# A change to a kernel

A Trainium2 kernel in raw Bass. Each change is traced through the code before it is run; then its result is given, and at the end why.

## The inputs

From the reference program:

~~~python
kernel_name = 'mk_flamingo_gated_d1_seqx_r4_42acc5'
~~~

The reference program's inputs, by name, type and shape:

~~~text
x: float32 [4, 512, 512]
ctx_1024: float32 [4, 512, 256]
g_xattn: float32 [1]
g_ffn: float32 [1]
L0_xattn_in_proj_w: float32 [512, 256]
L0_xattn_conv_w: float32 [512, 1, 4]
L0_xattn_conv_b: float32 [512]
L0_xattn_x_proj_w: float32 [48, 512]
L0_xattn_dt_proj_w: float32 [512, 16]
L0_xattn_dt_proj_b: float32 [512]
L0_xattn_A_log: float32 [512, 16]
L0_xattn_D: float32 [512]
L0_ffn_w_gate: float32 [2048, 512]
L0_ffn_w_up: float32 [2048, 512]
L0_ffn_w_down: float32 [512, 2048]
~~~

## The kernel

This version passes the check below. Parts that the changes do not touch are left out, as marked.

~~~python
from contextlib import ExitStack
import concourse.bass as bass
from concourse import mybir
F32 = mybir.dt.float32
BF16 = mybir.dt.bfloat16
FP8 = mybir.dt.float8e4
ALU = mybir.AluOpType
ACT = mybir.ActivationFunctionType
AX = mybir.AxisListType.X
P = 128
BATCH, L, D = 4, 512, 512
DC = 256
NS = 16
RANK = 16
TAPS = 4
F = 2048
NT = D // P
UNITS = BATCH * NT
KC = DC // P
NPROJ = RANK + 2 * NS
GW = 256
FC = F // GW
FK = F // P
WCH = 2048
NW = D * F // P // WCH
LN_EPS, RMS_EPS, Q_EPS = 1e-5, 1e-6, 1e-5
MAGIC = 1.5 * 2.0 ** 23
CH = 2
NCH = NS // CH
NDB = 4
NPR = 4
DK = 3
DPARTS = -(-FK // DK)
HR = FK // 4
VE, RR, NMR, M2, REC, XS, SS, MSQ, RH, F1, M3, REC2, FAC, MH = range(14)
CS, CC, OSC = (14, 15), (16, 17), (18, 19)
LEAD = 32
class Chain:
    def __init__(self, eng, sem, base, lead=0, apart=None):
        self.eng, self.sem, self.at, self.apart = eng, sem, base + lead, apart
    def do(self, ins):
        ins.then_inc(self.sem, 1)
        self.at = self.at + 1
    def settle(self):
        self.eng.wait_ge(self.sem, self.at)
        if self.apart is not None and not isinstance(self.at, int):
            self.apart(self.eng)
    def step(self, ins):
        self.do(ins)
        self.settle()
def build(nc, x, ctxT, g_x, g_f, w_in, w_conv, b_conv, w_xp, w_dt, b_dt, a_log, d_skip, w_gate, w_up, w_down,
          b_rows, out):
    with ExitStack() as stack:
        def sb(name, shape, dt=F32):
            return stack.enter_context(nc.sbuf_tensor(name, shape, dt))
        def ps(name, shape, dt=F32):
            return stack.enter_context(nc.psum_tensor(name, shape, dt))
        def sem(name):
            return stack.enter_context(nc.semaphore(name))
        dt_all = sb("dt_all", [P, UNITS, L])
        x1 = dt_all[:, :, :].rearrange("p s (t c) -> p s t c", t=NT)
        u2_all = sb("u2_all", [P, UNITS, L])
        wq_gu = sb("wq_gu", [P, NT, FC, 2, GW], FP8)
        wq_dn = sb("wq_dn", [P, FK, D], FP8)
        ident = sb("ident", [P, P])
        ident_b = sb("ident_b", [P, P], BF16)
        ones = sb("ones", [P, P])
        neg_half = sb("neg_half", [P, UNITS])
        a_raw = sb("a_raw", [P, NT, NS])
        a_neg = sb("a_neg", [P, UNITS, NS])
        d_raw = sb("d_raw", [P, NT])
        d_half = sb("d_half", [P, UNITS])
        g_raw = sb("g_raw", [P, 2])
        tgate = sb("tgate", [P, 2])
# ... lines 75 to 79 left out
        k_out = sb("k_out", [P, 1])
        z_mv = sb("z_mv", [P, UNITS, 2])
        z_rstd = sb("z_rstd", [P, UNITS])
        z_nmr = sb("z_nmr", [P, UNITS])
        xdT = sb("xdT", [P, BATCH, NT, NPROJ])
        c_cur = sb("c_cur", [P, NT, NS])
        zn = sb("zn", [P, L])
        zt = sb("zt", [P, L])
        szT = sb("szT", [P, NT * P])
        st_x = sb("st_x", [P, UNITS, 6])
        w_xp_sb = sb("w_xp_sb", [P, NT, NPROJ])
        w_cv = sb("w_cv", [P, NT, TAPS])
# ... lines 92 to 95 left out
        def carve(area, at, cols, dt=F32):
            v = area[:, at:at + cols]
            return v if dt == F32 else v.bitcast(dt)
        h_main = carve(area_f, 0, F)
        hqT = [carve(area_f, 2048 + 1024 * i, F // 2, BF16).rearrange("p (k t) -> p k t", t=P) for i in range(2)]
# ... lines 101 to 105 left out
        mv = carve(area_f, 6664, 2)
        sm = carve(area_f, 6672, 32)
        sq_out = carve(area_f, 6704, F // 2, BF16)
        h_late = carve(area_s, 0, F)
        def h_of(t):
            return h_main if not isinstance(t, int) or t < UNITS - NT or t % 2 else h_late
        db = [carve(area_s, 1024 * i, 1024).rearrange("p (n l) -> p n l", n=CH) for i in range(NDB)]
        h_st = [carve(area_s, 4096 + L * i, L) for i in range(2)]
# ... lines 114 to 128 left out
        d_buf = [carve(area_s, L * (NT + i), L) for i in range(NT)]
        pA = ps("pA", [P, 2, 512])
        pC = ps("pC", [P, 2, 512])
        pY = ps("pY", [P, 512])
        pG = [ps("pG0", [P, 512]), ps("pG1", [P, 512])]
        pT = ps("pT", [P, 512])
        px = [pA[:, 0, :], pA[:, 1, :], pC[:, 0, :], pC[:, 1, :]]
        pv = [pG[0][:, :], pG[1][:, :], pA[:, 0, :], pA[:, 1, :]]
        names = """tick c_small c_ctx0 c_ctx c_x c_w c_bst c_g0 c_g1 c_g2
                   k_const k_acc k_tap k_conv k_th k_u k_px k_xdp k_xd k_tr k_xdT k_v k_av k_e k_ln k_d1 k_mx k_c k_dt
                   k_st k_zs k_a
                   k_abs k_ws k_wm k_p1 k_p2 k_p3
                   d_xz0 d_xz1 d_xr0 d_xr1 d_bbc0 d_bbc1 d_bbc2 d_bbc3 d_out0 d_out1
                   s_ccur s_exp s_dbu s_scan s_mul s_cb s_ytr s_du s_skip s_zn s_zt s_sz s_szp s_szT s_y s_x1
                   f_bn f_rr f_nm f_xn f_xs f_xm f_xqp f_xqT f_gu f_t f_a f_h f_sq f_mh f_rh f_hs f_hm
                   f_hqp f_hqT f_dn f_o""".split()
        S = {n: sem(n) for n in names}
        prime_by = {
            "sp": "c_bst d_out0 d_out1",
            "pe": "s_cb s_ytr s_szp k_tr f_dn",
            "gp": "s_dbu s_x1 s_sz k_conv",
            "act": "s_zn s_szT f_hqT k_xd k_xdT",
            "dve": "k_tap k_u k_mx k_dt s_scan s_mul s_y f_h f_o f_nm f_hs",
        }
        primed = " ".join(prime_by.values()).split()
        block = stack.enter_context(nc.Block())
        def alone(eng):
            eng.sem_inc(S["tick"], 1)
        def w(eng, name, value):
            if isinstance(value, int) and value <= 0:
                return
            eng.wait_ge(S[name], value + (LEAD if name in primed else 0))
            if not isinstance(value, int) and eng is nc.gpsimd:
                alone(eng)
        def prime(eng, text):
            for name in text.split():
                eng.sem_inc(S[name], LEAD)
        def chain(eng, name, base):
            return Chain(eng, S[name], base, LEAD if name in primed else 0)
        def inc(ins, name):
            ins.then_inc(S[name], 1)
        def phase1_done(eng):
            w(eng, "k_dt", UNITS)
            w(eng, "c_bst", 16 * BATCH)
        def ternary(m, c):
            return wq_gu[:, c, :, m, :] if m < 2 else wq_dn[:, NT * c:NT * c + NT, :]
        def as_ternary(m, v):
            return v.rearrange("p (c f) -> p c f", f=GW if m < 2 else D)
        def raw(m, c):
            return stage[m][:, c * WCH:(c + 1) * WCH] if isinstance(c, int) else stage[m][:, bass.ds(c * WCH, WCH)]
        abs_out = wq_dn[:, 0:2 * NT, :].rearrange("p k d -> p (k d)").bitcast(BF16)
        W_STEPS = {
# ... lines 181 to 185 left out
        for s, c in [(0, c) for c in range(NW)]:
            W_STEPS[0].setdefault(6 + 2 * c, []).append(("p2", (1, c)))
            W_STEPS[3].setdefault(3 + 2 * c, []).append(("p2", (2, c)))
        GATE_SLOT = {"pe": {c: 9 + c for c in range(FC)}, "act": {c: 10 + c for c in range(FC - 2)},
                     "dve": {c: 11 + c for c in range(FC - 2)}}
        LATE_GATES = {FC - 2: 0, FC - 1: 0}
        def gate_bank(c):
            return pG[(c + 1) % 2]
        def merged(s, slots, tables):
            steps = {}
            for t in tables:
                for n, fs in t.items():
                    steps.setdefault(n, []).extend(fs)
            if isinstance(s, int):
                for n, fs in W_STEPS.get(s, {}).items():
                    for name, arg in fs:
                        if name in slots:
                            steps.setdefault(n, []).append(lambda f=slots[name], a=arg: f(a))
            return steps
        @block.sync
        def _(sp):
            prime(sp, prime_by["sp"])
            for b in range(BATCH):
                sp.dma_start(ctx_sb[:, :, b, :], ctxT[b].rearrange("(k p) l -> p k l", p=P)).then_inc(S["c_ctx0" if b == 0 else "c_ctx"], 16)
                if b == 0:
                    sp.dma_start(w_in_sb, w_in.rearrange("(k p) e -> p k e", p=P)).then_inc(S["c_small"], 16)
                    sp.dma_start(w_cv[:, :, :], w_conv).then_inc(S["c_small"], 16)
                    sp.dma_start(b_cv[:, :], b_conv).then_inc(S["c_small"], 16)
            sp.dma_start(stage[0].rearrange("p (k f) -> p k f", k=NT), w_gate.rearrange("(k p) f -> p k f", p=P)).then_inc(S["c_g0"], 16)
            one = lambda v: v.rearrange("(a n) -> a n", a=1)
            for dst, src in ((w_xp_sb[:, :, :], w_xp.rearrange("(t p) n -> p t n", p=P)), (w_dt_sb[0:RANK, :], w_dt),
                             (w_dt_sb[RANK:RANK + 1, :], one(b_dt)), (a_raw[:, :, :], a_log), (d_raw[:, :], d_skip),
# ... lines 218 to 221 left out
            def store_b(b):
                w(sp, "k_xd", 2 * b + 2)
                sp.dma_start(at(b_rows, b), xd[RANK:RANK + NS, :]).then_inc(S["c_bst"], 16)
            def at(t, b):
                return t[b] if isinstance(b, int) else t[bass.ds(b, 1)].rearrange("a l d -> (a l) d")
            def load_unit(r, k):
                s = NT * r + k
                w(sp, "s_zn", s - 1)
                w(sp, "s_x1", s - 1)
                xb, t, j = at(x, r), k % NT, k % 2
                sp.dma_start(xz[j], xb[t * P:(t + 1) * P, :]).then_inc(S[f"d_xz{j}"], 16)
                sp.dma_start(xr[j].rearrange("p (t c) -> p t c", t=NT),
                             xb[:, t * P:(t + 1) * P].rearrange("(t p) c -> p t c", p=P)).then_inc(S[f"d_xr{j}"], 16)
            def load_b(r):
                for q in range(4):
                    if not (isinstance(r, int) and r == 0):
                        w(sp, "s_dbu", (r * NT - 1) * NCH + 2 * q + 2)
                    sp.dma_start(b_bc[:, 4 * q:4 * q + 4, :], at(b_rows, r)[4 * q:4 * q + 4, :].partition_broadcast(P)).then_inc(S[f"d_bbc{q}"], 16)
            def store(r, k):
                t = NT * r + k
                if isinstance(t, int) and t < 0:
                    return
                while k < 0:
                    r, k = r - 1, k + NT
                w(sp, "f_o", t + 1)
                sp.dma_start(at(out, r)[k * P:(k + 1) * P, :], o_buf[k % 2]).then_inc(S[f"d_out{k % 2}"], 16)
            def span(r):
                for k in range(-1, NT - 1):
                    load_unit(r, k + 1)
                    if k == -1:
                        load_b(r)
                    store(r, k - 6)
# ... lines 254 to 256 left out
            load_b(0)
            w(sp, "k_u", UNITS)
            load_unit(0, 0)
            load_unit(0, 1)
# ... lines 261 to 272 left out
            for j in range(2):
                w(sp, f"d_out{j}", 16 * UNITS // 2)
        @block.tensor
        def _(pe):
# ... lines 277 to 280 left out
            def project(b):
                for t in range(NT):
                    w(pe, "k_tap", 4 * (2 * b + t // 2) - 4)
                    for k in range(KC):
                        mm = pe.matmul(px[t], w_in_sb[:, k, t * P:(t + 1) * P], _row(ctx_sb[:, k, :, :], b),
                                       start=(k == 0), stop=(k == KC - 1))
                    inc(mm, "k_px")
# ... lines 288 to 291 left out
            def w_total(m):
                w(pe, "k_abs", NW * m + NW)
                bank = (pC[:, 0, :], pG[1][:, :], pG[0][:, :])[m]
                inc(pe.matmul(bank[:, 0:NW], ones[:, :], w_sum[:, NW * m:NW * m + NW], start=True, stop=True), "k_ws")
            w_total(0)
            w(pe, "c_w", 7 * 16)
            with pe.Fori(0, BATCH) as b:
# ... lines 299 to 304 left out
                for k in range(NT):
                    mm = pe.transpose(pT[:, k * NPROJ:(k + 1) * NPROJ], xd[0:NPROJ, k * P:(k + 1) * P], ident[0:NPROJ, 0:NPROJ])
                inc(mm, "k_tr")
                for t in range(NT):
# ... lines 309 to 313 left out
            def c_bcast(s, n):
                if n == 0:
                    w(pe, "s_ccur", s + 1)
                w(pe, "s_mul", s * NS + n - 1)
                for k in range(NT):
                    mm = pe.transpose(pC[:, n % 2, k * P:(k + 1) * P], c_cur[:, k, n:n + 1].to_broadcast([P, P]), ident[:, :])
                inc(mm, "s_cb")
            def y_sum(n, src):
                for k in range(NT):
                    mm = pe.matmul(pY[:, k * P:(k + 1) * P], src[:, k * P:(k + 1) * P], ident[:, :], is_transpose=True,
                                   start=(n == 0 and k == 0), stop=(n == NS and k == NT - 1), skip_group_check=True)
                inc(mm, "s_ytr")
            def z_transpose(s, done):
                w(pe, "s_sz", s + 1)
                w(pe, "f_o", done)
                for i, src in enumerate((zt, zn)):
                    for k in range(NT):
                        mm = pe.matmul(pT[:, k * P:(k + 1) * P], src[:, k * P:(k + 1) * P], ident[:, :], is_transpose=True,
                                       start=(i == 0 and k == 0), stop=(i == 1 and k == NT - 1), skip_group_check=True)
                inc(mm, "s_szp")
            def norm(t, j, bank, at, before):
                def xq_tr():
                    w(pe, "f_xm", t + 1)
                    for name, value in before:
                        w(pe, name, value)
                    for k in range(NT):
                        mm = pe.transpose(bank[:, k * P:(k + 1) * P], xn[:, k * P:(k + 1) * P], ident[:, :])
                    inc(mm, "f_xqp")
                return {at: [xq_tr]}
            def gates(t, j, slots, shared):
                def gate_up(c):
                    if c == 0:
                        w(pe, "f_xqT", t + 1)
                    if shared and c < 2:
                        w(pe, "f_hqT", HR * t - 1 + c)
                    w(pe, "f_h", FC * t + c - 1)
                    alone(pe)
                    for k in range(NT):
                        mm = pe.matmul(gate_bank(c)[:, :], xqT[j][:, k, :], wq_gu[:, k, c, :, :].rearrange("p m f -> p (m f)"),
                                       start=(k == 0), stop=(k == NT - 1))
                    inc(mm, "f_gu")
                return {slot: [lambda c=c: gate_up(c)] for c, slot in slots.items()}
            def round_h(t, j, banks, slots, shared):
                def hq_tr(r):
                    if r == 0:
                        w(pe, "f_hm", t + 1)
                    if r == 1 and shared:
                        w(pe, "f_xqT", t + 2)
                    w(pe, "f_hqT", HR * t + r - len(banks) + 1)
                    for k in range(4):
                        mm = pe.transpose(banks[r % len(banks)][:, k * P:(k + 1) * P], h_of(t)[:, (4 * r + k) * P:(4 * r + k + 1) * P],
                                          ident[:, :])
                    inc(mm, "f_hqp")
                return _at((slots[r], lambda r=r: hq_tr(r)) for r in range(HR))
            def down_out(t, j, before):
                def down(part):
                    if part == 0:
                        w(pe, "f_hqT", HR * t + HR)
                        w(pe, "f_o", t)
                        for name, value in before:
                            w(pe, name, value)
                        alone(pe)
                    for k in range(part * DK, min(part * DK + DK, FK)):
                        mm = pe.matmul(pT[:, :], hqT[j][:, k, :], wq_dn[:, k, :], start=(k == 0), stop=(k == FK - 1))
                    if part == DPARTS - 1:
                        inc(mm, "f_dn")
                return {part: [lambda part=part: down(part)] for part in range(DPARTS)}
            def unit(s, j, t1, t2, t3):
                tables = [{8: [lambda: z_transpose(s, 0 if t3 is None else t3 + 1)]}]
                if t3 is not None:
                    tables.append(down_out(t3, j, [("s_szT", s)]))
                if t1 is not None:
                    tables.append(norm(t1, j, pG[0], 5, [("f_h", FC * t1)]))
                if t2 is not None:
                    tables.append(round_h(t2, 1 - j, (pG[1], pG[0]), (5, 7, 7, 9), True))
                if t1 is not None:
                    tables.append(gates(t1, j, GATE_SLOT["pe"], True))
                steps = merged(s, {"sum": w_total}, tables)
                for n in range(NS + 1):
                    if n < NS:
                        c_bcast(s, n)
                    if n >= 1:
                        if n == 1:
                            w(pe, "s_y", s)
                        w(pe, "s_mul", s * NS + n)
                        y_sum(n - 1, p_st[(n - 1) % NPR])
                    for f in steps.get(n, []):
                        f()
                w(pe, "s_skip", s + 1)
                y_sum(NS, du_skip)
            _units(pe, unit)
            _flush(lambda t, j: norm(t, j, pT[:, :], 8, [("s_szT", UNITS), ("f_o", t - 2)]),
                   lambda t, j: gates(t, j, {c: c for c in range(FC)}, False),
                   lambda t, j: round_h(t, j, [pA[:, 0, :], pA[:, 1, :], pC[:, 0, :], pC[:, 1, :]], (4, 5, 6, 7), False),
                   lambda t, j: down_out(t, j, [("s_szT", UNITS), ("f_xqT", min(t + 3, UNITS))]))
        @block.gpsimd
        def _(gp):
            prime(gp, prime_by["gp"])
            inc(gp.memset(ident[:, :], 0.0), "k_const")
            inc(gp.memset(ones[:, :], 1.0), "k_const")
            inc(gp.memset(neg_half[:, :], -0.5), "k_const")
            w(gp, "k_const", 3)
            inc(gp.affine_select(out=ident[:, :], in_=ident[:, :], compare_op=ALU.not_equal, fill=1.0, base=0,
                                 pattern=[[-1, P]], channel_multiplier=1), "k_const")
            w(gp, "k_const", 4)
            inc(gp.tensor_copy(ident_b[:, :], ident[:, :]), "k_const")
            inc(gp.memset(dtl[0:32, :], 1.0), "k_const")
            with gp.Fori(0, BATCH) as b:
                for t in range(NT):
                    w(gp, "k_tap", 4 * (2 * b + t // 2) + 3 + t % 2)
                    w(gp, "k_acc", 2 * (b * NT + t) + 2)
                    inc(gp.tensor_tensor(xc[t][:, 1:L], xc[t][:, 1:L], xb[t][:, 1:L], ALU.add), "k_conv")
            with gp.Fori(0, BATCH) as b:
                for t in range(NT):
                    i = b * NT + t
                    w(gp, "k_d1", i + 1)
                    inc(gp.tensor_tensor(d_buf[t], _row(dt_all, i), d_buf[t], ALU.subtract), "k_c")
            w(gp, "k_st", 2 * UNITS)
            zc = chain(gp, "k_zs", 0)
            zc.step(gp.tensor_scalar(z_rstd[:, :], z_mv[:, :, 1], LN_EPS, None, ALU.add))
# ... lines 434 to 437 left out
            def residual(s, j):
                w(gp, "s_y", s + 1)
                w(gp, f"d_xr{j}", (s // 2) * 16 + 16)
                inc(gp.tensor_tensor(_row(dt_all, s), szT[:, :], xr[j], ALU.add), "s_x1")
            def z_gate(s):
                w(gp, "s_zt", s + 1)
                inc(gp.tensor_tensor(zt[:, :], zt[:, :], zn[:, :], ALU.mult), "s_sz")
            def x_rstd(t):
                w(gp, "f_bn", 3 * t + 3)
                w(gp, "f_xn", t)
                inc(gp.tensor_tensor(sm[:, RR:RR + 1], sm[:, VE:VE + 1], neg_half[:, 0:1], ALU.pow), "f_rr")
            def h_rstd(t):
                w(gp, "f_mh", 3 * t + 3)
                inc(gp.tensor_tensor(sm[:, RH:RH + 1], sm[:, MSQ:MSQ + 1], neg_half[:, 0:1], ALU.pow), "f_rh")
            def unit(s, j, t1, t2, t3):
                w(gp, "s_dbu", s * NCH - NCH)
                inc(gp.tensor_tensor(du[j], _row(dt_all, s), _row(u2_all, s), ALU.mult), "s_du")
                w(gp, "s_du", s + 1)
                for c in range(NCH):
                    if c % 2 == 0:
                        w(gp, f"d_bbc{c // 2}", (s // NT) * 16 + 16)
                    w(gp, "s_scan", s * NS + CH * (c - NDB) + CH)
                    inc(gp.tensor_tensor(db[c % NDB], du[j].rearrange("p (a l) -> p a l", a=1).to_broadcast([P, CH, L]),
                                         b_bc[:, CH * c:CH * c + CH, :], ALU.mult), "s_dbu")
                    if c == 2 and not (isinstance(s, int) and s == 0):
                        residual(s - 1, 1 - j)
                    if c == 3:
                        if t1 is not None:
                            x_rstd(t1)
                        if t2 is not None:
                            h_rstd(t2)
                        z_gate(s)
            _units(gp, unit)
            residual(UNITS - 1, 1)
            _flush(lambda t, j: {4: [lambda: x_rstd(t)]}, None, lambda t, j: {1: [lambda: h_rstd(t)]}, None)
        @block.scalar
        def _(act):
            prime(act, prime_by["act"])
            def w_abs(m, c, chunk, dst):
                inc(act.activation(dst, chunk, ACT.Abs, accum_out=w_sum[:, NW * m + c:NW * m + c + 1] if isinstance(c, int)
                                   else w_sum[:, bass.ds(c + NW * m, 1)], saturate=False), "k_abs")
            def w_scale(m, chunk):
                inc(act.activation(chunk, chunk, ACT.Copy, scale=w_inv[:, m:m + 1], bias=MAGIC), "k_p1")
            w(act, "c_small", 48)
            def conv_starts(b, q):
                for t in (2 * q, 2 * q + 1):
                    i = b * NT + t
                    w(act, "k_px", i + 1)
                    w(act, "k_u", i - 3)
                    inc(act.activation(xc[t], px[t], ACT.Identity, scale=w_cv[:, t, TAPS - 1:TAPS], bias=b_cv[:, t:t + 1]), "k_acc")
                    inc(act.activation(xb[t][:, 1:L], px[t][:, 0:L - 1], ACT.Copy, scale=w_cv[:, t, TAPS - 2:TAPS - 1]), "k_acc")
            def silu_tanhs(b, q):
                for t in (2 * q, 2 * q + 1):
                    w(act, "k_conv", b * NT + t + 1)
                    inc(act.activation(th[t], xc[t], ACT.Tanh, scale=0.5), "k_th")
            def gate_sum(b):
                w(act, "k_abs", b)
                w_abs(0, b, raw(0, b), abs_out)
            _pairs(act, conv_starts, silu_tanhs)
            w(act, "c_g0", 16)
            for b in range(BATCH):
# ... lines 499 to 507 left out
            with act.Fori(0, BATCH) as b:
                w(act, "k_xdp", b + 1)
                w(act, "c_bst", 16 * b)
                inc(act.activation(xd[0:NPROJ, :], pY[0:NPROJ, :], ACT.Copy, scale=0.5), "k_xd")
                inc(act.activation(dtl[0:RANK, :], pY[0:RANK, :], ACT.Copy, scale=0.5), "k_xd")
                w(act, "k_tr", b + 1)
                inc(act.activation(xdT[:, bass.ds(b, 1), :, :].rearrange("p a t n -> p (a t n)"), pT[:, 0:NT * NPROJ],
                                   ACT.Copy, scale=0.5), "k_xdT")
                w(act, "k_st", NT * b + NT)
                for t in range(NT):
# ... lines 518 to 521 left out
                for t in range(NT):
                    i = b * NT + t
                    w(act, "k_av", i + 1)
                    alone(act)
                    inc(act.activation(_row(dt_all, i), _row(dt_all, i), ACT.Exp, scale=-1.0), "k_e")
                for t in range(NT):
                    i = b * NT + t
                    w(act, "k_e", i + 1)
                    w(act, "k_dt", i - 3)
                    alone(act)
                    inc(act.activation(l_buf[t], _row(dt_all, i), ACT.Ln, bias=1.0), "k_ln")
                w(act, "k_abs", NW + b)
                w_abs(1, b, raw(1, b), abs_out)
# ... lines 535 to 538 left out
            def p1(mc):
                w(act, "k_wm", 3 * mc[0] + 3)
                w(act, "k_ws", mc[0] + 1)
                w_scale(mc[0], raw(*mc))
            def p3(mc):
                w(act, "k_p2", NW * mc[0] + mc[1] + 1)
                inc(act.activation(ternary(*mc), as_ternary(mc[0], raw(*mc)), ACT.Copy, bias=-MAGIC, saturate=False), "k_p3")
            def absolute(mc):
                w(act, "c_g2", 16)
                w(act, "k_abs", NW * mc[0] + mc[1])
                w_abs(mc[0], mc[1], raw(*mc), abs_out)
            def norm(t, j, bank, at):
                def normalise():
                    w(act, "f_nm", t + 1)
                    w(act, "f_xqp", t)
                    inc(act.activation(xn.rearrange("p (a c) -> p a c", a=NT), _tile(x1, t), ACT.Identity, scale=sm[:, RR:RR + 1],
                                       bias=sm[:, NMR:NMR + 1]), "f_xn")
                def scale_x():
                    w(act, "f_xs", 6 * t + 6)
                    inc(act.activation(xn, xn, ACT.Copy, scale=sm[:, XS:XS + 1], bias=MAGIC), "f_xm")
                def copy_xqT():
                    w(act, "f_xqp", t + 1)
                    w(act, "f_gu", FC * (t - 1))
                    inc(act.activation(xqT[j], bank.rearrange("p (k t) -> p k t", t=P), ACT.Copy, bias=-MAGIC), "f_xqT")
                return {at[0]: [normalise], at[1]: [scale_x], at[2]: [copy_xqT]}
            def gates(t, j, slots):
                def gate_tanh(c):
                    w(act, "f_gu", FC * t + c + 1)
                    w(act, "f_h", FC * t + c - 1)
                    inc(act.activation(t_buf[c % 2], gate_bank(c)[:, 0:GW], ACT.Tanh, scale=sm[:, CS[j]:CS[j] + 1]), "f_t")
                return _at((slot, lambda c=c: gate_tanh(c)) for c, slot in slots.items())
            def round_h(t, j, banks, slots):
                h = h_of(t)
                def squares():
                    w(act, "f_h", FC * t + FC)
                    w(act, "f_sq", t)
                    inc(act.activation(sq_out, h, ACT.Square, accum_out=sm[:, SS:SS + 1]), "f_sq")
                def scale_h():
                    w(act, "f_hs", 5 * t + 5)
                    inc(act.activation(h, h, ACT.Copy, scale=sm[:, FAC:FAC + 1], bias=MAGIC), "f_hm")
                def copy_hqT(r):
                    w(act, "f_hqp", HR * t + r + 1)
                    w(act, "f_dn", t - 1)
                    inc(act.activation(hqT[j][:, 4 * r:4 * r + 4, :], banks[r % len(banks)].rearrange("p (k t) -> p k t", t=P),
                                       ACT.Copy, bias=-MAGIC), "f_hqT")
                return _at([(slots[0], squares), (slots[1], scale_h)] + [(slots[2 + r], lambda r=r: copy_hqT(r)) for r in range(HR)])
            def unit(s, j, t1, t2, t3):
                def exponential(n):
                    w(act, "s_scan", s * NS + n - 1)
                    inc(act.activation(pA[:, n % 2, :], _row(dt_all, s), ACT.Exp,
                                       scale=a_neg[:, bass.ds(s, 1), n:n + 1].rearrange("p a n -> p (a n)")), "s_exp")
                def z_norm():
                    w(act, f"d_xz{j}", (s // 2) * 16 + 16)
                    w(act, "s_szp", s)
                    inc(act.activation(zn[:, :], xz[j], ACT.Identity, scale=z_rstd[:, bass.ds(s, 1)],
                                       bias=z_nmr[:, bass.ds(s, 1)]), "s_zn")
                    w(act, "s_zn", s + 1)
                    inc(act.activation(zt[:, :], zn[:, :], ACT.Tanh, scale=0.5), "s_zt")
                def z_copy():
                    w(act, "s_szp", s + 1)
                    w(act, "s_x1", s)
                    inc(act.activation(szT[:, :], pT[:, :], ACT.Copy, scale=tgate[:, 0:1]), "s_szT")
                def skip():
                    w(act, "s_ytr", (NS + 1) * s)
                    inc(act.activation(du_skip, _row(u2_all, s), ACT.Copy, scale=d_half[:, bass.ds(s, 1)]), "s_skip")
                tables = []
                if t2 is not None:
                    tables.append(gates(t2, 1 - j, LATE_GATES))
                tables.append({0: [z_norm], 9: [z_copy], 14: [skip]})
                if t1 is not None:
                    tables.append(norm(t1, j, pG[0], (2, 4, 6)))
                if t2 is not None:
                    tables.append(round_h(t2, 1 - j, (pG[1], pG[0]), (1, 4, 6, 8, 8, 10)))
                if t1 is not None:
                    tables.append(gates(t1, j, GATE_SLOT["act"]))
                steps = merged(s, {"p1": p1, "p3": p3, "abs": absolute}, tables)
                exponential(0)
                w(act, "s_cb", s * NS)
                inc(act.activation(c_cur[:, :, :], xdT[:, bass.ds(s // NT, 1), :, RANK + NS:NPROJ].rearrange("p a t n -> p (a t) n"),
                                   ACT.Copy), "s_ccur")
                for n in range(NS):
                    if n + 1 < NS:
                        exponential(n + 1)
                    for f in steps.get(n, []):
                        f()
            _units(act, unit)
            _flush(lambda t, j: norm(t, j, pT[:, :], (5, 7, 9)), lambda t, j: gates(t, j, {c: c for c in range(FC)}),
                   lambda t, j: round_h(t, j, [pA[:, 0, :], pA[:, 1, :], pC[:, 0, :], pC[:, 1, :]], (0, 2, 4, 5, 6, 7)), None,
                   lambda t, j: gates(t, j, LATE_GATES))
        @block.vector
        def _(dve):
            prime(dve, prime_by["dve"])
            w(dve, "c_small", 48)
            def taps(b, q):
                tc = chain(dve, "k_tap", 4 * (2 * b + q))
                for lag in (2, 3):
                    for t in (2 * q, 2 * q + 1):
                        if lag == 2:
                            w(dve, "k_acc", 2 * (b * NT + t) + 2)
                        else:
                            w(dve, "k_tap", 4 * (2 * b + q) + 1 + t % 2)
                        v = xb[t][:, lag:L]
                        tc.do(dve.scalar_tensor_tensor(out=v, in0=px[t][:, 0:L - lag], scalar=w_cv[:, t, TAPS - 1 - lag:TAPS - lag],
                                                       in1=v, op0=ALU.mult, op1=ALU.add))
            def silus(b, q):
                for t in (2 * q, 2 * q + 1):
                    i = b * NT + t
                    w(dve, "k_th", i + 1)
                    inc(dve.scalar_tensor_tensor(out=_row(u2_all, i), in0=th[t], scalar=1.0, in1=xc[t],
                                                 op0=ALU.add, op1=ALU.mult), "k_u")
            _pairs(dve, taps, silus)
            def w_means(m):
                mc = chain(dve, "k_wm", 3 * m)
                w(dve, "k_ws", m + 1)
                bank = (pC[:, 0, :], pG[1][:, :], pG[0][:, :])[m]
                mc.step(dve.tensor_reduce(w_mean[:, m:m + 1], bank[:, 0:NW], AX, ALU.add))
                mc.step(dve.tensor_scalar(w_mean[:, m:m + 1], w_mean[:, m:m + 1], 1.0 / (F * D), Q_EPS, ALU.mult, ALU.max))
                mc.step(dve.reciprocal(w_inv[:, m:m + 1], w_mean[:, m:m + 1]))
                if m == 1:
                    inc(dve.tensor_scalar(k_gate[:, :], w_mean[:, 0:1], 0.5 / 127.0, None, ALU.mult), "k_a")
                    inc(dve.tensor_scalar(k_prod[:, :], w_mean[:, 0:1], 0.5 / 127.0 ** 2, w_mean[:, 1:2], ALU.mult, ALU.mult), "k_a")
                if m == 2:
                    inc(dve.tensor_scalar(k_out[:, :], w_mean[:, 2:3], 1.0 / 127.0, tgate[:, 1:2], ALU.mult, ALU.mult), "k_a")
            def w_clip(chunk):
                inc(dve.tensor_scalar(chunk, chunk, MAGIC - 1.0, MAGIC + 1.0, ALU.max, ALU.min), "k_p2")
            w_means(0)
            w(dve, "k_a", 2)
# ... lines 666 to 669 left out
            for c in range(NW):
                w(dve, "k_p1", c + 1)
                w_clip(raw(0, c))
                w(dve, "k_p2", c + 1)
                inc(dve.tensor_scalar(ternary(0, c), as_ternary(0, raw(0, c)), -MAGIC, None, ALU.add, saturate=False), "k_p3")
            w(dve, "c_x", 16)
            with dve.Fori(0, BATCH) as b:
# ... lines 677 to 688 left out
                for t in range(NT):
# ... lines 690 to 692 left out
                    inc(dve.tensor_tensor(_row(dt_all, i), l_buf[t], d_buf[t], ALU.add), "k_dt")
            w(dve, "k_st", UNITS)
            for i in range(UNITS):
                inc(dve.bn_aggr(z_mv[:, i, :], st_x[:, i, :]), "k_st")
            phase1_done(dve)
            w(dve, "k_a", 3)
            def p2(mc):
                w(dve, "k_p1", NW * mc[0] + mc[1] + 1)
                w_clip(raw(*mc))
            col = lambda i: sm[:, i:i + 1]
            def norm(t, j, at):
                def stats():
                    bc = chain(dve, "f_bn", 3 * t)
                    w(dve, "s_x1", (t // NT) * NT + NT)
                    w(dve, "f_rr", t)
                    bc.step(dve.bn_stats(st6, _tile(x1, t)))
                    alone(dve)
                    bc.step(dve.bn_aggr(mv, st6))
                    bc.do(dve.tensor_scalar(col(VE), mv[:, 1:2], 1.0 + RMS_EPS, RMS_EPS * LN_EPS, ALU.mult, ALU.add))
                def nmr():
                    w(dve, "f_rr", t + 1)
                    inc(dve.tensor_scalar(col(NMR), mv[:, 0:1], -1.0, col(RR), ALU.mult, ALU.mult), "f_nm")
                xc_ = chain(dve, "f_xs", 6 * t)
                cs, cc = col(CS[j]), col(CC[j])
                def x_max():
                    w(dve, "f_xn", t + 1)
                    xc_.do(dve.tensor_reduce(col(M2), xn, AX, ALU.max, apply_absolute_value=True))
                def x_clip():
                    xc_.settle()
                    xc_.do(dve.tensor_scalar(col(M2), col(M2), Q_EPS, None, ALU.max))
                def x_recip():
                    xc_.settle()
                    xc_.do(dve.reciprocal(col(REC), col(M2)))
                    xc_.do(dve.tensor_scalar(cs, col(M2), k_gate[:, :], None, ALU.mult))
                    xc_.do(dve.tensor_scalar(cc, col(M2), k_prod[:, :], col(M2), ALU.mult, ALU.mult))
                def x_scale():
                    xc_.settle()
                    xc_.do(dve.tensor_scalar(col(XS), col(REC), 127.0, None, ALU.mult))
                a, b, c = at
                return {a: [stats], b: [nmr], c: [x_max], c + .02: [x_clip], c + .04: [x_recip], c + .06: [x_scale]}
            def gates(t, j, slots):
                h = h_of(t)
                def gated(c):
                    w(dve, "f_t", FC * t + c + 1)
                    inc(dve.scalar_tensor_tensor(out=t_buf[c % 2], in0=t_buf[c % 2], scalar=1.0, in1=gate_bank(c)[:, 0:GW],
                                                 op0=ALU.add, op1=ALU.mult), "f_a")
                def times_up(c):
                    w(dve, "f_a", FC * t + c + 1)
                    inc(dve.tensor_tensor(h[:, c * GW:(c + 1) * GW], t_buf[c % 2], gate_bank(c)[:, GW:2 * GW], ALU.mult), "f_h")
                return _at([x for c, slot in slots.items() for x in ((slot - .5, lambda c=c: gated(c)), (slot, lambda c=c: times_up(c)))])
            def round_h(t, j, at):
                cc, osc = col(CC[j]), col(OSC[j])
                hc = chain(dve, "f_hs", 5 * t)
                def h_max():
                    w(dve, "f_h", FC * t + FC)
                    inc(dve.tensor_reduce(col(MH), h_of(t), AX, ALU.max, apply_absolute_value=True), "f_mh")
                def mean_sq():
                    mc = chain(dve, "f_mh", 3 * t + 1)
                    w(dve, "f_sq", t + 1)
                    mc.step(dve.tensor_scalar(col(MSQ), col(SS), cc, cc, ALU.mult, ALU.mult))
                    mc.do(dve.tensor_scalar(col(MSQ), col(MSQ), 1.0 / F, RMS_EPS, ALU.mult, ALU.add))
                def h_factor():
                    w(dve, "f_rh", t + 1)
                    hc.do(dve.tensor_scalar(col(F1), cc, col(RH), None, ALU.mult))
                def h_clip():
                    w(dve, "f_mh", 3 * t + 1)
                    hc.settle()
                    hc.do(dve.tensor_scalar(col(M3), col(MH), col(F1), Q_EPS, ALU.mult, ALU.max))
                def h_recip():
                    hc.settle()
                    hc.do(dve.reciprocal(col(REC2), col(M3)))
                    hc.do(dve.tensor_scalar(osc, col(M3), k_out[:, :], None, ALU.mult))
                def h_scale():
                    hc.settle()
                    hc.do(dve.tensor_scalar(col(FAC), col(REC2), 127.0, col(F1), ALU.mult, ALU.mult))
                a, b, c = at
                return {a: [h_max], b: [mean_sq], c + .01: [h_factor], c + .03: [h_clip], c + .05: [h_recip], c + .07: [h_scale]}
            def down_out(t, j):
                def output():
                    w(dve, "f_dn", t + 1)
                    w(dve, f"d_out{j}", (t // 2) * 16)
                    inc(dve.scalar_tensor_tensor(out=o_buf[j].rearrange("p (a c) -> p a c", a=NT),
                                                 in0=pT[:, :].rearrange("p (a c) -> p a c", a=NT), scalar=col(OSC[j]),
                                                 in1=_tile(x1, t), op0=ALU.mult, op1=ALU.add), "f_o")
                return {6: [output]}
            def unit(s, j, t1, t2, t3):
                tables = []
                if t2 is not None:
                    tables.append(gates(t2, 1 - j, LATE_GATES))
                    tables.append(round_h(t2, 1 - j, (1, 2, 3)))
                if t1 is not None:
                    tables.append(norm(t1, j, (0, 1, 3)))
                    tables.append(gates(t1, j, GATE_SLOT["dve"]))
                if t3 is not None:
                    tables.append(down_out(t3, j))
                steps = merged(s, {"mean": w_means, "p2": p2}, tables)
                for n in range(NS + 1):
                    if n < NS:
                        w(dve, "s_exp", s * NS + n + 1)
                        w(dve, "s_dbu", s * NCH + n // CH + 1)
                        w(dve, "s_mul", s * NS + n - 1)
                        inc(dve.tensor_tensor_scan(h_st[n % 2], pA[:, n % 2, :], db[(n // CH) % NDB][:, n % CH, :], 0.0,
                                                   ALU.mult, ALU.add), "s_scan")
                    _run(steps, n - .5, n)
                    if n >= 1:
                        m = n - 1
                        w(dve, "s_scan", s * NS + m + 1)
                        w(dve, "s_cb", s * NS + m + 1)
                        w(dve, "s_ytr", (NS + 1) * s + m - NPR + (0 if m < NPR else 1))
                        inc(dve.tensor_tensor(p_st[m % NPR], h_st[m % 2], pC[:, m % 2, :], ALU.mult), "s_mul")
                    _run(steps, n, n + .5)
                w(dve, "s_ytr", (NS + 1) * (s + 1))
                w(dve, "s_szT", s + 1)
                inc(dve.tensor_tensor(szT[:, :], pY[:, :], szT[:, :], ALU.mult), "s_y")
            _units(dve, unit)
            _flush(lambda t, j: norm(t, j, (3, 4, 6)), lambda t, j: gates(t, j, {c: c + 1 for c in range(FC)}),
                   lambda t, j: round_h(t, j, (0, 1, 2)), down_out, lambda t, j: gates(t, j, LATE_GATES))
def _row(t, s):
    return t[:, bass.ds(s, 1), :].rearrange("p a l -> p (a l)")
def _tile(x1, t):
    return x1[:, bass.ds((t // NT) * NT, NT), bass.ds(t % NT, 1), :].rearrange("p a t c -> p a (t c)")
def _pairs(eng, early, late):
    def body(b, first):
        early(b, 0)
        if not first:
            late(b - 1, 1)
        early(b, 1)
        late(b, 0)
    body(0, True)
    with eng.Fori(1, BATCH) as b:
        body(b, False)
    late(BATCH - 1, 1)
def _units(eng, unit):
    for s in range(NT + 2):
        unit(s, s % 2, s - NT if s >= NT else None, s - NT - 1 if s > NT else None, None)
    with eng.Fori(NT // 2 + 1, UNITS // 2) as p:
        for j in range(2):
            s = 2 * p + j
            unit(s, j, s - NT, s - NT - 1, s - NT - 2)
def _at(pairs):
    table = {}
    for slot, f in pairs:
        table.setdefault(slot, []).append(f)
    return table
def _run(steps, lo, hi):
    for slot in sorted(k for k in steps if lo <= k < hi):
        for f in steps[slot]:
            f()
def _flush(norm, gates, round_h, down_out, late_gates=None):
    def run(parts):
        steps = {}
        for f, t in parts:
            if f is not None and 0 <= t < UNITS:
                for slot, fs in f(t, t % 2).items():
                    steps.setdefault(slot, []).extend(fs)
        _run(steps, -1, NS + 1)
    run([(late_gates, UNITS - NT - 1), (norm, UNITS - NT)])
    for t in range(UNITS - NT, UNITS + 2):
        run([(round_h, t - 1), (gates, t), (down_out, t - 2)] + ([(norm, t + 1)] if t + 1 < UNITS else []))
_OUT = (BATCH, L, D)
def kernel(**inputs):
    import numpy as np
    import concourse.bacc as bacc
    from concourse.bass_utils import run_bass_kernel_spmd
    pre = "L0_xattn_"
    a = {n: np.asarray(v) for n, v in inputs.items()}
    by_partition = lambda v: v.reshape((NT, P) + v.shape[1:]).swapaxes(0, 1)
    arrays = {
        "x": a["x"],
        "ctxT": a["ctx_1024"].transpose(0, 2, 1),
        "g_x": a["g_xattn"],
        "g_f": a["g_ffn"],
        "w_in": a[pre + "in_proj_w"].T,
        "w_conv": by_partition(a[pre + "conv_w"][:, 0, :]),
        "b_conv": by_partition(a[pre + "conv_b"]),
        "w_xp": a[pre + "x_proj_w"].T,
        "w_dt": a[pre + "dt_proj_w"].T,
        "b_dt": a[pre + "dt_proj_b"],
        "a_log": by_partition(a[pre + "A_log"]),
        "d_skip": by_partition(a[pre + "D"]),
        "w_gate": a["L0_ffn_w_gate"].T,
        "w_up": a["L0_ffn_w_up"].T,
        "w_down": a["L0_ffn_w_down"].T,
    }
    arrays = {n: np.ascontiguousarray(v) for n, v in arrays.items()}
    nc = bacc.Bacc("TRN2", target_bir_lowering=False, num_devices=1)
    aps = [nc.dram_tensor(n, v.shape, F32, kind="ExternalInput").ap() for n, v in arrays.items()]
    b_rows = nc.dram_tensor("b_rows", (BATCH, NS, L), F32, kind="Internal").ap()
    out = nc.dram_tensor("out", _OUT, F32, kind="ExternalOutput").ap()
    build(nc, *aps, b_rows, out)
    r = run_bass_kernel_spmd(nc, [arrays], core_ids=[0])
    return r.results[0]["out"]
~~~

## The check

Each version is built for the chip and then run in the instruction-level simulator with its race detector on. The run must end, and the outputs must be finite and agree with the reference within bounds. A version can fail by a data race, a semaphore race, a deadlock, NaN or inf, wrong values, a read of memory that it has not written, or a refusal by the build. The simulator fills memory that was never written with NaN and refuses most reads of bytes that still belong to an earlier tile.

## Change 1, to the kernel above

~~~diff
--- before.py
+++ after.py
@@ -355,8 +355,7 @@
                 return {slot: [lambda c=c: gate_up(c)] for c, slot in slots.items()}
             def round_h(t, j, banks, slots, shared):
                 def hq_tr(r):
-                    if r == 0:
-                        w(pe, "f_hm", t + 1)
+                    w(pe, "f_hm", HR * t + r + 1)
                     if r == 1 and shared:
                         w(pe, "f_xqT", t + 2)
                     w(pe, "f_hqT", HR * t + r - len(banks) + 1)
@@ -402,9 +401,9 @@
                 w(pe, "s_skip", s + 1)
                 y_sum(NS, du_skip)
             _units(pe, unit)
-            _flush(lambda t, j: norm(t, j, pT[:, :], 8, [("s_szT", UNITS), ("f_o", t - 2)]),
+            _flush(lambda t, j: norm(t, j, pT[:, :], 8.2, [("s_szT", UNITS), ("f_o", t - 2)]),
                    lambda t, j: gates(t, j, {c: c for c in range(FC)}, False),
-                   lambda t, j: round_h(t, j, [pA[:, 0, :], pA[:, 1, :], pC[:, 0, :], pC[:, 1, :]], (4, 5, 6, 7), False),
+                   lambda t, j: round_h(t, j, [pA[:, 0, :], pA[:, 1, :], pC[:, 0, :], pC[:, 1, :]], (5.6, 6.6, 7.6, 8.6), False),
                    lambda t, j: down_out(t, j, [("s_szT", UNITS), ("f_xqT", min(t + 3, UNITS))]))
         @block.gpsimd
         def _(gp):
@@ -573,15 +572,18 @@
                     w(act, "f_h", FC * t + FC)
                     w(act, "f_sq", t)
                     inc(act.activation(sq_out, h, ACT.Square, accum_out=sm[:, SS:SS + 1]), "f_sq")
-                def scale_h():
+                def scale_h(r):
                     w(act, "f_hs", 5 * t + 5)
-                    inc(act.activation(h, h, ACT.Copy, scale=sm[:, FAC:FAC + 1], bias=MAGIC), "f_hm")
+                    quarter = h[:, 4 * r * P:(4 * r + 4) * P]
+                    inc(act.activation(quarter, quarter, ACT.Copy, scale=sm[:, FAC:FAC + 1], bias=MAGIC), "f_hm")
                 def copy_hqT(r):
                     w(act, "f_hqp", HR * t + r + 1)
                     w(act, "f_dn", t - 1)
                     inc(act.activation(hqT[j][:, 4 * r:4 * r + 4, :], banks[r % len(banks)].rearrange("p (k t) -> p k t", t=P),
                                        ACT.Copy, bias=-MAGIC), "f_hqT")
-                return _at([(slots[0], squares), (slots[1], scale_h)] + [(slots[2 + r], lambda r=r: copy_hqT(r)) for r in range(HR)])
+                rounds = range(HR)
+                return _at([(slots[0], squares)] + [(slots[1][r], lambda r=r: scale_h(r)) for r in rounds]
+                           + [(slots[2][r], lambda r=r: copy_hqT(r)) for r in rounds])
             def unit(s, j, t1, t2, t3):
                 def exponential(n):
                     w(act, "s_scan", s * NS + n - 1)
@@ -608,7 +610,7 @@
                 if t1 is not None:
                     tables.append(norm(t1, j, pG[0], (2, 4, 6)))
                 if t2 is not None:
-                    tables.append(round_h(t2, 1 - j, (pG[1], pG[0]), (1, 4, 6, 8, 8, 10)))
+                    tables.append(round_h(t2, 1 - j, (pG[1], pG[0]), (1, (4, 5, 6, 7), (6, 8, 8, 10))))
                 if t1 is not None:
                     tables.append(gates(t1, j, GATE_SLOT["act"]))
                 steps = merged(s, {"p1": p1, "p3": p3, "abs": absolute}, tables)
@@ -622,8 +624,9 @@
                     for f in steps.get(n, []):
                         f()
             _units(act, unit)
-            _flush(lambda t, j: norm(t, j, pT[:, :], (5, 7, 9)), lambda t, j: gates(t, j, {c: c for c in range(FC)}),
-                   lambda t, j: round_h(t, j, [pA[:, 0, :], pA[:, 1, :], pC[:, 0, :], pC[:, 1, :]], (0, 2, 4, 5, 6, 7)), None,
+            _flush(lambda t, j: norm(t, j, pT[:, :], (5.2, 7.2, 9)), lambda t, j: gates(t, j, {c: c for c in range(FC)}),
+                   lambda t, j: round_h(t, j, [pA[:, 0, :], pA[:, 1, :], pC[:, 0, :], pC[:, 1, :]],
+                                          (1.2, (4.5, 5.5, 6.5, 7.5), (6.6, 7.6, 8.6, 9.6))), None,
                    lambda t, j: gates(t, j, LATE_GATES))
         @block.vector
         def _(dve):
@@ -805,8 +808,8 @@
                 w(dve, "s_szT", s + 1)
                 inc(dve.tensor_tensor(szT[:, :], pY[:, :], szT[:, :], ALU.mult), "s_y")
             _units(dve, unit)
-            _flush(lambda t, j: norm(t, j, (3, 4, 6)), lambda t, j: gates(t, j, {c: c + 1 for c in range(FC)}),
-                   lambda t, j: round_h(t, j, (0, 1, 2)), down_out, lambda t, j: gates(t, j, LATE_GATES))
+            _flush(lambda t, j: norm(t, j, (2.2, 4.1, 6.2)), lambda t, j: gates(t, j, {c: c + 1 for c in range(FC)}),
+                   lambda t, j: round_h(t, j, (1.2, 3.2, 4.2)), down_out, lambda t, j: gates(t, j, LATE_GATES))
 def _row(t, s):
     return t[:, bass.ds(s, 1), :].rearrange("p a l -> p (a l)")
 def _tile(x1, t):
@@ -841,14 +844,15 @@
 def _flush(norm, gates, round_h, down_out, late_gates=None):
     def run(parts):
         steps = {}
-        for f, t in parts:
+        for f, t, shift in parts:
             if f is not None and 0 <= t < UNITS:
                 for slot, fs in f(t, t % 2).items():
-                    steps.setdefault(slot, []).extend(fs)
-        _run(steps, -1, NS + 1)
-    run([(late_gates, UNITS - NT - 1), (norm, UNITS - NT)])
-    for t in range(UNITS - NT, UNITS + 2):
-        run([(round_h, t - 1), (gates, t), (down_out, t - 2)] + ([(norm, t + 1)] if t + 1 < UNITS else []))
+                    steps.setdefault(slot + shift, []).extend(fs)
+        _run(steps, -NS, 2 * NS)
+    t = UNITS - NT
+    run([(late_gates, t - 1, -2), (norm, t, -2), (round_h, t - 1, 0), (gates, t, 8), (down_out, t - 2, 8), (norm, t + 1, 8)])
+    for t in range(UNITS - NT + 1, UNITS + 2):
+        run([(round_h, t - 1, 0), (gates, t, 0), (down_out, t - 2, 0)] + ([(norm, t + 1, 0)] if t + 1 < UNITS else []))
 _OUT = (BATCH, L, D)
 def kernel(**inputs):
     import numpy as np
~~~

### Trace

1. The hunks, in diff order.
- PE `hq_tr(r)` waits `f_hm` at `HR * t + r + 1` for each r, instead of `t + 1` once.
- PE `_flush`: the norm slot goes from 8 to 8.2, and the round slots from (4,5,6,7) to (5.6,6.6,7.6,8.6).
- ACT `scale_h(r)` scales one 512-column quarter of `h` and increments `f_hm` each time. Its slots become nested tuples.
- ACT unit: quarters at 4,5,6,7 and copies at 6,8,8,10.
- ACT `_flush`: norm (5.2,7.2,9), squares 1.2, quarters 4.5 to 7.5, copies 6.6 to 9.6.
- DVE `_flush`: norm (2.2,4.1,6.2), round_h (1.2,3.2,4.2).
- `_flush.run`: each part carries a shift. The first two runs merge into one: late_gates(11) and norm(12) at -2, round_h(11) at 0, and gates(12), down_out(10), norm(13) at +8.
- The gpsimd `_flush` call is untouched: norm `{4: ...}`, round_h `{1: ...}`.

2. Counts of `f_hm`. HR = FK // 4 = 4. For t=0 the quarters raise it to 1,2,3,4 and PE waits for 1,2,3,4. For t=5 it reaches 21..24 and PE waits for 21..24. For t=15 it is 61..64. `f_hm` is not primed and the printed code has no other waiter. Quarter r covers columns 512r to 512r+511; the transposes of round r read blocks 4r..4r+3, the same columns. Counts and bytes agree.

3. Does a late quarter of `h` meet the next tile's writes in the main units? `times_up(0)` of t+1 writes `h[:, 0:256]` after `f_t`, which follows `f_gu`, and `gate_up(0)` waits `f_hqT` at `HR * t - 1 + c`, so rounds 0..2 of the old tile are copied. `gate_up(1)` waits for all four. Columns 1536 and up are written by c=6,7, later still. `FAC` is rewritten only after `f_h` of the next tile is complete, behind the same chain. These closing waits remain.

4. Do the ACT and PE slots in a unit block each other? PE step 5 needs quarter 0 (ACT 4). PE step 7, r=1 and r=2, needs quarters 1 and 2 (ACT 5, 6), `f_xqT` (ACT 6) and copy 0 (ACT 6). PE step 9 needs quarter 3 (ACT 7) and copy 1 (ACT 8), and copy 1 needs transpose 1. There is no cycle among these.

5. `_flush` on PE, first run (t=12): hq0(11) 5.6, xq_tr(12) 6.2, hq1 6.6, hq2 7.6, gate(12,0) and down(10,0) at 8, hq3 8.6, and so on to xq_tr(13) at 16.2. Is `pT` shared unsafely? xq_tr(12) waits `f_o` 10. down(10) waits `f_xqT` min(13,16)=13, so the copy out of `pT` is done. xq_tr(13) waits `f_o` 11, so output(10) has read `pT`. The bank is handed over by waits.

6. `_flush` on DVE, first run. late_gates(11) lands at -2.5 and -2. norm(12): `stats` 0.2, `nmr` 2.1, `x_max` 4.2. round_h(11): `h_max` 1.2, `mean_sq` 3.2, `h_factor` 4.21. So the queue order is stats(12), h_max(11), nmr(12), mean_sq(11).

7. `_flush` on gpsimd, first run. norm(12) sits at 4 - 2 = 2. round_h(11) sits at 1 + 0 = 1. norm(13) sits at 12. `_run` sorts the slots, so the order is h_rstd(11), x_rstd(12), x_rstd(13). In the old code norm(12) ran in its own earlier run, so x_rstd(12) came first.

8. Can h_rstd(11) proceed? It executes `w(gp, "f_mh", 3 * t + 3)` = 36. `f_mh` is unprimed. Each tile gives 3: one from `h_max`, two from `mean_sq`. Through t=10 that is 33, and `h_max`(11) makes 34. Values 35 and 36 come only from `mean_sq`(11), at DVE slot 3.2.

9. Can DVE reach `mean_sq`(11)? At 2.1 it meets `nmr`(12), with `w(dve, "f_rr", t + 1)` = 13. `f_rr` is unprimed too and its only increment is in `x_rstd`. The units run t1 up to s=15, t1=11, giving 12. The 13th is x_rstd(12), behind h_rstd(11) on the gpsimd queue. The Trainium skill's PSUM page says the VectorE and GpSimdE queues are strict FIFO, and each engine follows one instruction stream, so a blocked wait is not passed. GpSimd waits for `f_mh` 36 and holds back `f_rr` 13; DVE waits for `f_rr` 13 and holds back `f_mh` 36. Neither semaphore has another incrementer in the printed code. The cycle closes.

10. Does anything before it stop the run first? stats(12) waits `s_x1` 16, supplied by `residual(UNITS - 1, 1)` ahead of the gpsimd flush, and `f_rr` 12, already met. h_max(11) waits `f_h` 96, fed by the late gates, whose ACT slots are -2. All these are reached.

11. Later runs, briefly. At t=13, gpsimd has h_rstd(12) at 1 and x_rstd(14) at 4; DVE has h_max 1.2, stats 2.2, mean_sq 3.2, nmr 4.1. There mean_sq precedes nmr, so the same table order is harmless. Only the -2 shift pulls nmr(12) (2.1) ahead of mean_sq(11) (3.2) while leaving x_rstd(12) (2) behind h_rstd(11) (1).

12. Weighing. The `f_hm` split is consistent, and the PSUM and `h` handovers examined are ordered. The merged first flush run contains a two-engine cycle that depends on no timing, so every schedule reaches it after the units finish. The forecast is a hang between gpsimd and vector at the start of the flush.

Verdict before the run: it deadlocks (chance of passing: 3 in 100).

### Result

The version deadlocked.

~~~text
DeadlockException: Deadlock detected!
simulate(): machine quiescent with 12 timeline(s) still parked — deadlock:
  Core 0: DVE waits for PL, PL waits for DVE.
  The program has branches, so an instruction said to be still to come may never run.
  Core 0: DVE is stuck at I-7093 (TensorScalarPtr, kernel.py:717): f_rr (Sem165) is 12 and must be >= 13. PL I-3394 (TensorTensor, kernel.py:447) would add 1, but comes 2 instructions after I-3391, where PL is stuck; 3 more instructions would add to it.
  Core 0: PL is stuck at I-3391 (TensorTensor, kernel.py:450): f_mh (Sem177) is 34 and must be >= 36. DVE I-7095 (TensorScalarPtr, kernel.py:755) would add 1, but comes 1 instruction after I-7093, where DVE is stuck; 13 more instructions would add to it.
  Core 0: ACT is stuck at I-4740 (EventSemaphore, just before kernel.py:553): f_nm (Sem166) is 44 and must be >= 45. DVE I-7093 (TensorScalarPtr, kernel.py:717) 
~~~

## Trying a fix

Steps 7 to 9 found it: DVE's `f_rr`, 12 of 13, is `nmr`(12); PL's `f_mh`, 34 of 36, is `h_rstd`(11). The -2 shift set it off. `x_rstd`(12) must precede `h_rstd`(11) on gpsimd; moving `h_rstd` from 1 to 3 also preserves later order. The ACT line is cut.

~~~diff
--- before.py
+++ after.py
@@ -469,5 +469,5 @@
             _units(gp, unit)
             residual(UNITS - 1, 1)
-            _flush(lambda t, j: {4: [lambda: x_rstd(t)]}, None, lambda t, j: {1: [lambda: h_rstd(t)]}, None)
+            _flush(lambda t, j: {4: [lambda: x_rstd(t)]}, None, lambda t, j: {3: [lambda: h_rstd(t)]}, None)
         @block.scalar
         def _(act):
~~~

In the first run `x_rstd`(12) stands at 2 and `h_rstd`(11) at 3, matching `nmr`(12) at 2.1 and `mean_sq`(11) at 3.2 on vector. In later runs 3 still precedes 4, as 3.2 precedes 4.1. No count or buffer changes. The risk is a fault hidden behind the hang: the shifted flush and the quartered `h` on scalar and tensor. Their slots, traced through the flush, show no cycle and keep the bank handovers, so a pass is likely. Chance of passing: 90 in 100.

The patched version passed the check.

The pass confirms that the cycle is gone and that no second fault stops this check, though the patched version was not run on a chip. The patch cures the fault: only two gpsimd instructions of the first flush run change places, and later runs keep `h_rstd` before `x_rstd`. No part of the change is given up. The quartered `h` and the other shifted slots passed together, so none is proven alone. The gpsimd table was not the only place to mend: with `nmr`(12) behind `mean_sq`(11) on vector, `h_rstd`(11) could have stayed first on gpsimd, though that was not run.

## Why change 1 failed

Two in-order engines hang when each stands at a wait whose missing increment lies behind the other's wait. The Trainium skill's PSUM page says that these queues are strict FIFO, from which it follows that a blocked wait holds the later instructions; the counts come from the code and the message.

The passing kernel ran norm(12) in its own earlier run, so the unchanged gpsimd slots could not set h_rstd(11) before x_rstd(12). A chip would hang too, though that is not run.

The trace in hindsight. Steps 7 to 9 decided it, and the message bears out their two opposite orders and their counts. The result confirms step 10 that stats(12) and h_max(11) were reached. The failing run got through the split `f_hm` counts of tiles 0 to 10 in the units, but stopped before it could test those of the flush, the `pT` handover or the claim of step 11 about later runs. The patched version leaves the lines of the first two as they are. It moves h_rstd(12) of step 11 from 1 to 3, still before x_rstd(14) at 4, so its pass agrees with all three without testing any alone. No deciding step rested on left-out lines.

To carry over. When separate runs of a slot-sorted schedule are merged or shifted, list the new order on every engine, including one whose tables the change leaves alone, and check for each pair of cross-engine waits that they do not both stand ahead of the increment that the other one needs.
